# A change to a kernel

A Trainium2 kernel in raw Bass. Each change is traced through the code before it is run; then its result is given, and at the end why.

## The inputs

From the reference program:

~~~python
kernel_name = 'mk_decoder_preln_d2_seqx_r8_9af73f'
~~~

The reference program's inputs, by name, type and shape:

~~~text
x: float32 [64, 64, 128]
ctx_768: float32 [64, 64, 96]
L0_attn_W_in: float32 [512, 128]
L0_attn_conv_w: float32 [256, 1, 4]
L0_attn_conv_b: float32 [256]
L0_attn_W_x: float32 [40, 256]
L0_attn_W_dt: float32 [256, 8]
L0_attn_b_dt: float32 [256]
L0_attn_A_log: float32 [256, 16]
L0_attn_D: float32 [256]
L0_attn_W_out: float32 [128, 256]
L0_xattn_Wq: float32 [128, 128]
L0_xattn_bq: float32 [128]
L0_xattn_Wk: float32 [96, 128]
L0_xattn_bk: float32 [128]
L0_xattn_Wv: float32 [96, 128]
L0_xattn_bv: float32 [128]
L0_xattn_Wo: float32 [128, 128]
L0_xattn_bo: float32 [128]
L0_ffn_Wg: float32 [128, 8]
L0_ffn_W1: float32 [8, 128, 512]
L0_ffn_b1: float32 [8, 512]
L0_ffn_W2: float32 [8, 512, 128]
L0_ffn_b2: float32 [8, 128]
L1_attn_in_proj_weight: float32 [384, 128]
L1_attn_in_proj_bias: float32 [384]
L1_attn_out_proj_weight: float32 [128, 128]
L1_attn_out_proj_bias: float32 [128]
L1_xattn_Wq: float32 [128, 128]
L1_xattn_bq: float32 [128]
L1_xattn_Wk: float32 [96, 128]
L1_xattn_bk: float32 [128]
L1_xattn_Wv: float32 [96, 128]
L1_xattn_bv: float32 [128]
L1_xattn_Wo: float32 [128, 128]
L1_xattn_bo: float32 [128]
L1_ffn_router_w: float32 [8, 128]
L1_ffn_gate_w: float32 [8, 128, 256]
L1_ffn_gate_b: float32 [8, 256]
L1_ffn_up_w: float32 [8, 128, 256]
L1_ffn_up_b: float32 [8, 256]
L1_ffn_down_w: float32 [8, 256, 128]
L1_ffn_down_b: float32 [8, 128]
~~~

## The kernel

This version passes the check below. Parts that the changes do not touch are left out, as marked.

~~~python
import numpy as np
from contextlib import ExitStack
import concourse.bass as bass
from concourse import mybir
BATCH, SEQ, D, DC = 64, 64, 128, 96
TOKENS = BATCH * SEQ
P = 128
GROUP = 512
TILES = GROUP // P
GROUPS = TOKENS // GROUP
EXPERTS = 8
HEADS, HD = 16, 8
# ... lines 13 to 34 left out
def bc(ap, axis, n):
    ap = ap.unsqueeze(axis)
    shape = list(ap.shape)
    shape[axis] = n
    return ap.broadcast_to(shape)
# ... lines 40 to 72 left out
def layer_norm_moments(v, link, ln):
    v.tensor_tensor(ln.sum[:, :], ln.stats[:, :, 1], ln.stats[:, :, 4], ALU.add)
    v.tensor_tensor(ln.diff[:, :], ln.stats[:, :, 1], ln.stats[:, :, 4], ALU.subtract)
# ... lines 76 to 79 left out
def layer_norm_apply(v, x, ln, xn):
    for t in range(TILES):
        ins = v.tensor_scalar(xn[:, t, :], x[:, t, :], ln.mean[:, t:t + 1], ln.rstd[:, t:t + 1],
                              ALU.subtract, ALU.mult)
# ... lines 84 to 91 left out
def mamba_phase(nc, pre, w, src, x):
    N = 16
# ... lines 94 to 100 left out
    CHUNKS = 4
    PER = N // CHUNKS
    DECAYS, DBXS, STATES, SCALED = 3, 4, 3, 3
    HALF = GROUP // 2
    with ExitStack() as ctx:
# ... lines 106 to 121 left out
        xs = m.sb("xs", [P, 3, 2, GROUP])
# ... lines 123 to 125 left out
        e1 = m.sb("e1", [P, 2, GROUP])
        e1p = m.sb("e1p", [P, 2, GROUP])
        lnv = m.sb("lnv", [P, 2, GROUP])
# ... lines 129 to 131 left out
        b_sb = m.sb("b_sb", [P, N, GROUP])
        dbx = m.sb("dbx", [P, DBXS, 2, GROUP])
# ... lines 134 to 148 left out
        xs_psum, zg_ready, xs_ready = m.sem("xs_psum"), m.sem("zg_ready"), m.sem("xs_ready")
        xd_psum, low_ready, c_psum, c_ready = m.sem("xd_psum"), m.sem("low_ready"), m.sem("c_psum"), m.sem("c_ready")
        bc_ready, bc_out = m.sem("bc_ready"), m.sem("bc_out")
        b_in = [m.sem(f"b_in{i}") for i in range(CHUNKS)]
        dt_psum, abs_ready, relu_ready = m.sem("dt_psum"), m.sem("abs_ready"), m.sem("relu_ready")
        soft_link, ln_ready = m.sem("soft_link"), m.sem("ln_ready")
        err_ready, fix_ready, dt_ready, u_ready = m.sem("err_ready"), m.sem("fix_ready"), m.sem("dt_ready"), m.sem("u_ready")
        da_ready, dbx_ready, scan_done = m.sem("da_ready"), m.sem("dbx_ready"), m.sem("scan_done")
# ... lines 157 to 160 left out
        NW = 10
        def xg(g):
            return x[:, g * TILES:(g + 1) * TILES, :]
        def bank(name, g):
            first = {"xT": pM[:, 0, :], "x0": pM[:, 1, :], "x1": pT[:, 0, :, :].rearrange("p a b -> p (a b)"),
                     "xd": pT[:, 1, :, :].rearrange("p a b -> p (a b)"), "dt0": pM[:, 0, :], "dt1": pM[:, 1, :],
                     "c": pY[:, :, :].rearrange("p a b -> p (a b)"),
                     "z0": pT[:, 0, :, :].rearrange("p a b -> p (a b)"),
                     "z1": pT[:, 1, :, :].rearrange("p a b -> p (a b)")}
            side = {"xd": 0, "yB": 1, "dt0": 0, "dt1": 1, "c": 0, "z0": 1, "z1": 0, "xT": 1, "out": 0, "x0": 1, "x1": 0}
            if g == 0 and name in first:
                return first[name]
            if g == 1 and name == "xT":
                return pM[:, 0, :]
            return pM[:, side[name], :]
        @block.sync
        def _(sp):
            def load(g, n, sem):
                sp.dma_start(x[:, g * TILES:(g + n) * TILES, :],
                             src.rearrange("(n p) d -> p n d", p=P)[:, g * TILES:(g + n) * TILES, :]
                             ).then_inc(sem, 16)
            load(0, 1, x_first)
            for buf, name in ((ident, "ident"), (w_in_t, "w_in_t"), (conv_b, "conv_b"), (w_x, "w_x"),
                              (w_dt, "w_dt"), (b_dt, "b_dt"), (a_neg, "a_log"), (d_skip, "d_skip"),
                              (w_out_t, "w_out_t")):
                sp.dma_start(everything(buf), w[name if name == "ident" else f"{pre}_{name}"]).then_inc(w_in, 16)
            sp.dma_start(conv_w, w[pre + "_conv_w"].rearrange("a b c -> (a b c)").partition_broadcast(P)
                         ).then_inc(w_in, 16)
            load(1, GROUPS - 1, x_rest)
            def send_rows(g):
                sp.wait_ge(bc_ready, g + 1)
                sp.dma_start(rows_bc[g % 2], bc_sb[:, :]).then_inc(bc_out, 16)
                sp.wait_ge(bc_out, 16 * (g + 1))
            def load_b(g, i):
                reach(sp, dbx_ready, (g - 1) * N + (i + 1) * PER)
                sp.dma_start(b_sb[:, i * PER:(i + 1) * PER, :],
                             rows_bc[g % 2, i * PER:(i + 1) * PER, :].partition_broadcast(P)).then_inc(b_in[i], 16)
            sp.wait_ge(x_first, 16)
            sp.wait_ge(x_rest, 16)
            for g in range(GROUPS):
                send_rows(g)
                for i in range(CHUNKS):
                    load_b(g, i)
        @block.gpsimd
        def _(pool):
            pool.memset(ln.minus_half[:, :], -0.5).then_inc(consts, 1)
            pool.memset(xnT[:, :, 0:PAD], 0.0).then_inc(consts, 1)
            pool.memset(zeros[:, :], 0.0).then_inc(consts, 1)
            pool.wait_ge(consts, 3)
            def rstd(g):
                pool.wait_ge(var_ready, g + 1)
                pool.tensor_tensor(ln.rstd[:, :], ln.var_eps[:, :], ln.minus_half[:, :],
                                   ALU.pow).then_inc(rstd_ready, 1)
            def normalised(g):
                pool.wait_ge(rstd_ready, g + 1)
                pool.wait_ge(xT_psum, g)
                for t in range(TILES):
                    ins = pool.tensor_scalar(xn[:, t, :], xg(g)[:, t, :], ln.mean[:, t:t + 1], ln.rstd[:, t:t + 1],
                                             ALU.subtract, ALU.mult)
                ins.then_inc(xn_ready, 1)
            def soft_fix(g):
                pool.wait_ge(ln_ready, g + 1)
                pool.wait_ge(err_ready, g + 1)
                pool.tensor_tensor(lnv[:, :, :], lnv[:, :, :], e1[:, :, :], ALU.subtract).then_inc(fix_ready, 1)
            def make_u(g):
                pool.wait_ge(dt_ready, g + 1)
                pool.wait_ge(xs_ready, g + 1)
                pool.tensor_tensor(u[:, g % 2, :, :], dt[:, g % 2, :, :], xs[:, g % 3, :, :],
                                   ALU.mult).then_inc(u_ready, 1)
                pool.wait_ge(u_ready, g + 1)
            def gate(g):
                pool.wait_ge(y_used, g + 1)
                pool.wait_ge(zg_ready, g + 1)
                pool.tensor_tensor(y_sum[:, :, :], y_sum[:, :, :], z[:, g % 2, :, :], ALU.mult).then_inc(y_ready, 1)
            def times_b(k):
                g, n = k // N, k % N
                if n % PER == 0:
                    pool.wait_ge(b_in[n // PER], 16 * (g + 1))
                reach(pool, scan_done, 2 * (k - DBXS + 1))
                pool.tensor_tensor(dbx[:, k % DBXS, :, :], u[:, g % 2, :, :], bc(b_sb[:, n, :], 1, 2),
# ... lines 241 to 251 stand in the diff
                if n == 8 and c >= 1:
                    gate(c - 1)
                if n == 13 and c + 1 < GROUPS:
                    soft_fix(c + 1)
                if n == 15 and c + 1 < GROUPS:
                    make_u(c + 1)
            gate(GROUPS - 1)
        @block.vector
        def _(v):
            v.memset(pA[:, :, :, 0:1], 0.0).then_inc(a_clear, 1)
            v.wait_ge(consts, 3)
            v.wait_ge(x_first, 16)
            link = linker(v, Count(chain, 0))
            def layer_norm(g):
                if g == 1:
                    v.wait_ge(x_rest, 16)
# ... lines 268 to 273 stand in the diff
                layer_norm_apply(v, xg(g), ln, xn).then_inc(xn_ready, 1)
                v.wait_ge(xn_ready, g + 1)
            def rounding_of_1p(g):
                v.wait_ge(soft_link, 2 * g + 2)
                v.scalar_tensor_tensor(e1[:, :, :], e1p[:, :, :], -1.0, e1[:, :, :], ALU.add,
                                       ALU.subtract).then_inc(err_ready, 1)
            def make_dt(g):
                reach(v, da_ready, 2 * (g - 1) * N)
                reach(v, u_ready, g - 1)
                v.wait_ge(fix_ready, g + 1)
                v.wait_ge(relu_ready, 2 * g + 2)
                v.tensor_tensor(dt[:, g % 2, :, :], lnv[:, :, :], relu[:, :, :], ALU.add).then_inc(dt_ready, 1)
            def scan(k, half):
                v.wait_ge(da_ready, 2 * k + half + 1)
                if half == 0:
                    v.wait_ge(dbx_ready, k + 1)
                    reach(v, ta_psum, k - STATES + 1)
                    reach(v, tb_psum, k - STATES + 1)
                v.tensor_tensor_scan(h[:, k % STATES, half, :],
                                     pA[:, (2 * k + half) % DECAYS, :, :].rearrange("p b t -> p (b t)"),
                                     dbx[:, k % DBXS, half, :], 0.0, ALU.mult, ALU.add).then_inc(scan_done, 1)
            def times_c(k):
                g, n = k // N, k % N
                v.wait_ge(tb_psum, k + 1)
                v.wait_ge(c_ready, g + 1)
                reach(v, tb_used, k)
                if n == 0:
                    reach(v, yb_psum, g - 1)
                for t in range(2):
                    c_col = cT[:, g % 2, 2 + t, n:n + 1]
                    if n == 0:
                        ins = v.tensor_scalar(acc[:, g % 2, t, :], pT[:, 1, t, :], c_col, None, ALU.mult)
                    else:
                        ins = v.scalar_tensor_tensor(acc[:, g % 2, t, :], pT[:, 1, t, :], c_col, acc[:, g % 2, t, :],
                                                     ALU.mult, ALU.add)
                ins.then_inc(tb_used, 1)
            def skip_first(g):
                v.wait_ge(y_psum, (g + 1) * N)
                reach(v, o_psum, g)
                for half in range(2):
                    ins = v.scalar_tensor_tensor(y_sum[:, half, 0:HALF], xs[:, g % 3, half, 0:HALF],
                                                 d_skip[:, half:half + 1], pY[:, half, :], ALU.mult, ALU.add)
                ins.then_inc(ya_used, 1)
            def skip_last(g):
                v.wait_ge(yb_psum, g + 1)
                for half in range(2):
                    ins = v.scalar_tensor_tensor(y_sum[:, half, HALF:GROUP], xs[:, g % 3, half, HALF:GROUP],
                                                 d_skip[:, half:half + 1],
                                                 bank("yB", g)[:, half * HALF:(half + 1) * HALF], ALU.mult, ALU.add)
                ins.then_inc(y_used, 1)
            def residual(g):
                v.wait_ge(o_psum, g + 1)
                v.tensor_tensor(xg(g), bank("out", g).rearrange("p (t d) -> p t d", d=D), xg(g),
                                ALU.add).then_inc(o_done, 1)
            layer_norm(0)
            normalised(0)
            v.wait_ge(w_in, 16 * NW)
            v.tensor_tensor(w_taps[:, :, :, :], conv_w.rearrange("p (a b c) -> p a b c", a=TAPS, b=2),
                            bc(w_in_t[:, 0:2, :], 1, TAPS), ALU.mult)
            v.wait_ge(a_exp, 1)
            v.tensor_scalar(a_neg[:, :, :], a_neg[:, :, :], -1.0, None, ALU.mult).then_inc(setup, 1)
            layer_norm(1)
            normalised(1)
            rounding_of_1p(0)
            v.wait_ge(xT_psum, 2)
# ... lines 339 to 345 stand in the diff
                    skip_first(c - 1)
                if k < K:
                    scan(k, 0)
                    scan(k, 1)
                if k >= 1:
                    times_c(k - 1)
                if n == 4 and c >= 1:
                    skip_last(c - 1)
                if n == 12 and c >= 1:
                    residual(c - 1)
                if n == 1 and c + 2 < GROUPS and k < K:
                    layer_norm(c + 2)
                if c + 1 < GROUPS:
                    if n == 8:
                        rounding_of_1p(c + 1)
                    if n == 12:
                        make_dt(c + 1)
            skip_first(GROUPS - 1)
            skip_last(GROUPS - 1)
            residual(GROUPS - 1)
        @block.scalar
        def _(act):
            act.preload_act_table_set(EXP_AND_LN)
            act.wait_ge(w_in, 16 * NW)
            act.activation(a_neg[:, :, :], a_neg[:, :, :], ACT.Exp).then_inc(a_exp, 1)
            act.wait_ge(setup, 1)
            act.wait_ge(consts, 3)
            act.wait_ge(a_clear, 1)
            def copy_xT(g):
                reach(act, z_psum, 2 * g)
                reach(act, xs_psum, 2 * g)
                act.wait_ge(xT_psum, g + 1)
                act.activation(xnT[:, :, PAD:PAD + SEQ], bank("xT", g).rearrange("p (b t) -> p b t", t=SEQ),
                               ACT.Identity).then_inc(xnT_ready, 1)
            def copy_z(g, half):
                reach(act, y_ready, g - 1)
                act.wait_ge(z_psum, 2 * g + half + 1)
                act.activation(z[:, g % 2, half, :], bank(f"z{half}", g), ACT.Identity).then_inc(z_ready, 1)
            def silu_z(g):
                act.wait_ge(z_ready, 2 * g + 2)
                act.activation(z[:, g % 2, :, :], z[:, g % 2, :, :], ACT.Silu).then_inc(zg_ready, 1)
            def silu_x(g):
                reach(act, y_used, g - 2)
                reach(act, u_ready, g - 2)
                for half in range(2):
                    act.wait_ge(xs_psum, 2 * g + half + 1)
                    ins = act.activation(xs[:, g % 3, half, :], bank(f"x{half}", g), ACT.Silu,
                                         bias=conv_b[:, half:half + 1])
                ins.then_inc(xs_ready, 1)
            def copy_rows(g):
                act.wait_ge(xd_psum, g + 1)
                reach(act, dt_psum, 2 * g)
                act.activation(dt_low[:, :], bank("xd", g)[32:32 + RANK, :], ACT.Identity).then_inc(low_ready, 1)
                reach(act, bc_out, 16 * g)
                reach(act, c_psum, g)
                act.activation(bc_sb[:, :], bank("xd", g)[0:32, :], ACT.Identity).then_inc(bc_ready, 1)
            def copy_c(g):
                act.wait_ge(c_psum, g + 1)
                reach(act, tb_used, (g - 1) * N)
                act.activation(cT[:, g % 2, :, :].rearrange("p t n -> p (t n)"), bank("c", g)[:, 0:TILES * N],
                               ACT.Identity).then_inc(c_ready, 1)
                act.wait_ge(c_ready, g + 1)
            def soft_half(g, half):
                reach(act, fix_ready, g)
                reach(act, dt_ready, g)
                act.wait_ge(dt_psum, 2 * g + half + 1)
                act.activation(e1[:, half, :], bank(f"dt{half}", g), ACT.Abs, bias=b_dt[:, half:half + 1]
                               ).then_inc(abs_ready, 1)
                act.activation(relu[:, half, :], bank(f"dt{half}", g), ACT.Relu, bias=b_dt[:, half:half + 1]
                               ).then_inc(relu_ready, 1)
            def soft_exp(g):
                act.wait_ge(abs_ready, 2 * g + 2)
                act.activation(e1[:, :, :], e1[:, :, :], ACT.Exp, scale=-1.0).then_inc(soft_link, 1)
                act.wait_ge(soft_link, 2 * g + 1)
                act.activation(e1p[:, :, :], e1[:, :, :], ACT.Identity, bias=1.0).then_inc(soft_link, 1)
            def logarithm(g):
                act.wait_ge(soft_link, 2 * g + 2)
                act.activation(lnv[:, :, :], e1p[:, :, :], ACT.Ln).then_inc(ln_ready, 1)
            def decay(k, half):
                g, n = k // N, k % N
# ... lines 426 to 447 left out
            for k in range(K + 2):
                c, n = k // N, k % N
                if k < K:
                    if n == 0:
                        act.wait_ge(dt_ready, c + 1)
# ... lines 453 to 482 left out
        def _(pe):
# ... lines 484 to 493 left out
            def project_z(g, half):
                if g == 0:
                    pe.wait_ge(xs_ready, 1)
# ... lines 497 to 516 left out
            def project_bcdt(g):
                pe.wait_ge(xs_ready, g + 1)
                for half in range(2):
                    ins = pe.matmul(bank("xd", g)[0:XD, :], w_x[:, half, :], xs[:, g % 3, half, :], start=(half == 0),
# ... lines 521 to 569 left out
            def turn_sum(g):
                pe.wait_ge(tb_used, (g + 1) * N)
                if g + 2 < GROUPS:
                    pe.wait_ge(xs_ready, g + 3)
# ... lines 574 to 657 left out
def sparse_ffn_phase(nc, pre, w, src, dst, gated):
# ... lines 659 to 668 left out
    with ExitStack() as ctx:
# ... lines 670 to 707 left out
        before = m.sb("before", [1, BLOCKS])
# ... lines 709 to 827 left out
        def _(v):
            link = linker(v, Count(chain, 0))
            def layer_norm(lo, hi):
# ... lines 831 to 834 left out
                v.tensor_tensor(diff[:, lo:hi], stats[:, lo:hi, 1], stats[:, lo:hi, 4], ALU.subtract)
# ... lines 836 to 840 left out
            def normal(g):
                v.wait_ge(rstd_ready, 1 if g == 0 else 2)
                for t in range(TILES):
                    n = g * TILES + t
                    ins = v.tensor_scalar(line[:, g, 0, t, 0:D], x[:, n, :], mean[:, n:n + 1], rstd[:, n:n + 1],
                                          ALU.subtract, ALU.mult)
                ins.then_inc(xn_ready, 1)
            def choose(g):
                v.wait_ge(lg_psum, g + 1)
                lg = bank[:, L0 + g % 2, 0:TPG].rearrange("p (t e) -> p t e", e=E)
                revt = bc(rev[:, :], 1, TILES)
                oh1, oh2 = oh[:, 0, :, :], oh[:, 1, :, :]
                link(v.tensor_reduce(max1[:, :], lg, AX.X, ALU.max))
                link(v.tensor_tensor(lgs[:, g, :, :], lg, bc(max1[:, :], 2, E), ALU.subtract))
                link(v.scalar_tensor_tensor(key1[:, :, :], lgs[:, g, :, :], 0.0, revt, ALU.is_ge, ALU.mult))
                link(v.tensor_reduce(kmax1[:, :], key1[:, :, :], AX.X, ALU.max))
                link(v.tensor_tensor(oh1, key1[:, :, :], bc(kmax1[:, :], 2, E), ALU.is_equal))
                link(v.scalar_tensor_tensor(l2[:, :, :], oh1, -3e38, lgs[:, g, :, :], ALU.mult, ALU.add))
                link(v.tensor_reduce(max2[:, g, :], l2[:, :, :], AX.X, ALU.max))
                link(v.tensor_tensor(key2[:, :, :], l2[:, :, :], bc(max2[:, g, :], 2, E), ALU.is_equal))
                link(v.tensor_tensor(key2[:, :, :], key2[:, :, :], revt, ALU.mult))
                link(v.tensor_reduce(kmax2[:, :], key2[:, :, :], AX.X, ALU.max))
                link(v.tensor_tensor(oh2, key2[:, :, :], bc(kmax2[:, :], 2, E), ALU.is_equal))
# ... lines 864 to 871 left out
            def place(g):
                v.wait_ge(rank_psum, g + 1)
                rank = bank[:, R0 + g % 2, 0:TPG].rearrange("p (t e) -> p t e", e=E)
                link(v.tensor_tensor(full[:, :, :], rank, bc(region[:, :], 1, TILES), ALU.add))
                link(v.tensor_tensor(at[:, :, :, :], oh[:, :, :, :], bc(full[:, :, :], 1, 2), ALU.mult))
# ... lines 877 to 897 left out
            link(v.tensor_tensor(over[:, :, :], bc(count[:, :], 2, 16), bc(plan[0:1, 0:16], 1, E), ALU.is_gt))
            link(v.tensor_reduce(nblk[:, :], over[:, :, :], AX.X, ALU.add))
            link(v.tensor_tensor(upto[:, :, :], plan[0:1, 16:16 + E * E].rearrange("p (a b) -> p a b", b=E),
                                 bc(nblk[:, :], 1, E), ALU.mult))
            link(v.tensor_reduce(incl[:, :], upto[:, :, :], AX.X, ALU.add))
            turn = plan[0:1, 16 + E * E:16 + E * E + BLOCKS]
            link(v.tensor_tensor(past[:, :, :], bc(turn, 2, E), bc(incl[:, :], 1, BLOCKS), ALU.is_ge))
            link(v.tensor_reduce(which[:, :], past[:, :, :], AX.X, ALU.add))
            link(v.tensor_tensor(past[:, :, :], past[:, :, :], bc(nblk[:, :], 1, BLOCKS), ALU.mult))
            link(v.tensor_reduce(before[:, :], past[:, :, :], AX.X, ALU.add))
            link(v.tensor_tensor(before[:, :], turn, before[:, :], ALU.subtract))
# ... lines 909 to 932 left out
            def answer(j):
                v.wait_ge(y_psum, j + 1)
                reach(v, y_out[j % XBUFS], 16 * SUBS * (j // XBUFS))
                v.tensor_tensor(yblk[:, j % XBUFS, :, :],
                                bank[:, Y0 + j % 2, 0:BLOCK].rearrange("p (s d) -> p s d", d=D),
                                bc(wbuf[:, j % WBUFS, W1 + W2 + MM:WCAT], 1, SUBS), ALU.add).then_inc(y_done, 1)
# ... lines 939 to 992 left out
        def _(pe):
# ... lines 994 to 1007 left out
            def ranks(g):
# ... lines 1009 to 1012 left out
                pe.matmul(out, ones_bf[:, :], bc(carry_bf[:, g % 2, :], 1, TILES), start=False, stop=False)
                for t in range(TILES - 1):
                    ins = pe.matmul(out[:, t + 1:TILES, :], ones_bf[:, :],
                                    bc(both[:, g % 2, t, :], 1, TILES - 1 - t), start=False, stop=(t == TILES - 2))
# ... lines 1017 to 1082 left out
def attention_stage(nc, m, pre, w, x, bank, ident, ctxT=None, guarded=False):
# ... lines 1084 to 1113 left out
    on = m.sb("on", [P, 2, TILES, D])
# ... lines 1115 to 1208 left out
    def pool_add_bias(pool, g):
# ... lines 1210 to 1215 left out
        pool.tensor_tensor(xg(g), xg(g), bc(bias[:, :], 1, TILES), ALU.add).then_inc(xb_ready, 1)
# ... lines 1217 to 1221 left out
    def less_max(v, n):
# ... lines 1223 to 1225 left out
        if guarded:
            v.wait_ge(lim_done, n + 1)
            v.scalar_tensor_tensor(out, s, -CLAMP, bc(smax[:, n % 4, :], 2, SEQ), ALU.max,
                                   ALU.subtract).then_inc(s_used, 1)
        else:
            v.wait_ge(max_done, n + 1)
            v.tensor_tensor(out, s, bc(smax[:, n % 4, :], 2, SEQ), ALU.subtract).then_inc(s_used, 1)
# ... lines 1233 to 1235 left out
    def normalise(v, q):
# ... lines 1237 to 1242 left out
        v.tensor_tensor(on[:, g % 2, 2 * k:2 * k + 2, :].rearrange("p t (h d) -> p t h d", d=HD),
                        o[:, :, :, 0:HD], bc(rden[:, :, :], 3, HD), ALU.mult).then_inc(o_used, 1)
    def residual(v, g, link=None):
# ... lines 1246 to 1248 left out
        if guarded:
            link(ins)
            v.wait_ge(mask_ready, 1)
            ins = v.copy_predicated(xg(g).rearrange("p t d -> p (t d)"),
                                    bc(nan_mask[:, 0:1].bitcast(I32)[:, 0], 1, GROUP),
# ... lines 1254 to 1260 left out
    def vector_start(v, link, x_wait):
# ... lines 1262 to 1267 left out
        v.tensor_copy(bv_cols[:, :], bc(bv_col[:, 0], 1, P))
# ... lines 1269 to 1276 left out
    def small_constants(v):
        v.wait_ge(w_in, 16 * NW)
        v.tensor_scalar(bq_scaled[:, :], bq[:, :], SCALE, None, ALU.mult)
        v.tensor_copy(bv_cols[:, :], bc(bv_col[:, 0], 1, P))
        v.tensor_scalar(bk_masked[:, :], mask[:, :], bk[:, 0:1], None, ALU.mult).then_inc(setup, 1)
    def vector_start_guarded(v, link):
# ... lines 1283 to 1289 left out
        for g in range(GROUPS):
            reach(v, xT_psum, g - 1)
            for t in range(TILES):
                n = g * TILES + t
                ins = v.tensor_scalar(on[:, g % 2, t, :], x[:, n, :], ln.mean[:, n:n + 1], ln.rstd[:, n:n + 1],
                                      ALU.subtract, ALU.mult)
# ... lines 1296 to 1611 left out
def dispatch_stage(nc, m, pre, w, att, x, bank, ident, gated):
# ... lines 1613 to 1704 left out
    def pool_normal(pool, g):
# ... lines 1706 to 1711 left out
        for t in range(TILES):
            ins = pool.tensor_scalar(line[:, g % RING, 0, t, 0:D], xg(g)[:, t, :], ln.mean[:, t:t + 1],
                                     ln.rstd[:, t:t + 1], ALU.subtract, ALU.mult)
# ... lines 1715 to 1740 left out
    def logits_read(v, link, g):
# ... lines 1742 to 1744 left out
        v.tensor_tensor(lgs[:, g, :, :], lg, bc(max1[:, :], 2, E), ALU.subtract).then_inc(lg_read, 1)
    st.logits_read = logits_read
    def choose(v, link, g):
        revt = bc(rev[:, :], 1, TILES)
# ... lines 1749 to 1752 left out
        link(v.tensor_tensor(oh1, key1[:, :, :], bc(kmax1[:, :], 2, E), ALU.is_equal))
        link(v.scalar_tensor_tensor(l2[:, :, :], oh1, -3e38, lgs[:, g, :, :], ALU.mult, ALU.add))
        link(v.tensor_reduce(max2[:, g, :], l2[:, :, :], AX.X, ALU.max))
        link(v.tensor_tensor(key2[:, :, :], l2[:, :, :], bc(max2[:, g, :], 2, E), ALU.is_equal))
        link(v.tensor_tensor(key2[:, :, :], key2[:, :, :], revt, ALU.mult))
        link(v.tensor_reduce(kmax2[:, :], key2[:, :, :], AX.X, ALU.max))
        link(v.tensor_tensor(oh2, key2[:, :, :], bc(kmax2[:, :], 2, E), ALU.is_equal))
# ... lines 1760 to 1766 left out
    def place(v, link, g):
# ... lines 1768 to 1772 left out
        v.tensor_tensor(full[:, :, :], rank, bc(region[:, :], 1, TILES), ALU.add).then_inc(rank_read, 1)
        v.wait_ge(rank_read, g + 1)
        link(v.tensor_tensor(at[:, :, :, :], oh[:, :, :, :], bc(full[:, :, :], 1, 2), ALU.mult))
# ... lines 1776 to 1778 left out
    def vector_table(v, link):
        v.scalar_tensor_tensor(tail[:, :], region[0:1, :], FAR, count[:, :], ALU.add, ALU.add).then_inc(tail_ready, 1)
        link(v.tensor_tensor(over[:, :, :], bc(count[:, :], 2, 16), bc(plan[0:1, 0:16], 1, E), ALU.is_gt))
        link(v.tensor_reduce(nblk[:, :], over[:, :, :], AX.X, ALU.add))
        link(v.tensor_tensor(upto[:, :, :], plan[0:1, 16:16 + E * E].rearrange("p (a b) -> p a b", b=E),
                             bc(nblk[:, :], 1, E), ALU.mult))
        link(v.tensor_reduce(incl[:, :], upto[:, :, :], AX.X, ALU.add))
        turn = plan[0:1, 16 + E * E:16 + E * E + BLOCKS]
        link(v.tensor_tensor(past[:, :, :], bc(turn, 2, E), bc(incl[:, :], 1, BLOCKS), ALU.is_ge))
        link(v.tensor_reduce(which[:, :], past[:, :, :], AX.X, ALU.add))
        link(v.tensor_tensor(past[:, :, :], past[:, :, :], bc(nblk[:, :], 1, BLOCKS), ALU.mult))
        link(v.tensor_reduce(earlier[:, :], past[:, :, :], AX.X, ALU.add))
        link(v.tensor_tensor(earlier[:, :], turn, earlier[:, :], ALU.subtract))
# ... lines 1792 to 1833 left out
    def ranks(pe, g):
# ... lines 1835 to 1839 left out
        pe.matmul(out, ones_bf[:, :], bc(carry_bf[:, g % 2, :], 1, TILES), start=False, stop=False)
        for t in range(TILES - 1):
            ins = pe.matmul(out[:, t + 1:TILES, :], ones_bf[:, :],
                            bc(both[:, g % 2, t, :], 1, TILES - 1 - t), start=False, stop=(t == TILES - 2))
# ... lines 1844 to 1871 left out
def expert_stage(nc, m, pre, w, d, x, bank, ident, ya, gated, homes=None):
# ... lines 1873 to 1946 left out
    def answer(v, j):
        v.wait_ge(y_psum, j + 1)
        reach(v, y_out[j % XBUFS], 16 * SUBS * (j // XBUFS))
        v.tensor_tensor(yblk[:, j % XBUFS, :, :],
                        bank[:, Y0 + j % 2, 0:BLOCK].rearrange("p (s d) -> p s d", d=D),
                        bc(wbuf[:, j % WBUFS, W1 + W2 + MM:WCAT], 1, SUBS), ALU.add).then_inc(y_done, 1)
# ... lines 1953 to 2310 left out
~~~

## The check

Each version is built for the chip and then run in the instruction-level simulator with its race detector on. The run must end, and the outputs must be finite and agree with the reference within bounds. A version can fail by a data race, a semaphore race, a deadlock, NaN or inf, wrong values, a read of memory that it has not written, or a refusal by the build. The simulator fills memory that was never written with NaN and refuses most reads of bytes that still belong to an earlier tile.

## Change 1, to the kernel above

~~~diff
--- before.py
+++ after.py
@@ -241,11 +241,12 @@
                                    ALU.mult).then_inc(dbx_ready, 1)
             rstd(0)
             rstd(1)
-            soft_fix(0)
-            make_u(0)
+            pool.wait_ge(b_in[0], 16)
+            pool.wait_ge(dbx_ready, 1)
             for k in range(K):
                 c, n = k // N, k % N
-                times_b(k)
+                if k != 0:
+                    times_b(k)
                 if n == 5 and c + 2 < GROUPS:
                     rstd(c + 2)
                     normalised(c + 2)
@@ -268,6 +269,17 @@
                 reach(v, xn_ready, g)
                 layer_norm_stats(v, link, xg(g), ln)
                 v.tensor_tensor(ln.var_eps[:, :], ln.m2[:, :], ln.dm2[:, :], ALU.add).then_inc(var_ready, 1)
+            def first_products():
+                v.wait_ge(ln_ready, 1)
+                v.wait_ge(err_ready, 1)
+                v.tensor_tensor(lnv[:, :, :], lnv[:, :, :], e1[:, :, :], ALU.subtract).then_inc(fix_ready, 1)
+                make_dt(0)
+                v.wait_ge(dt_ready, 1)
+                v.wait_ge(xs_ready, 1)
+                v.tensor_tensor(u[:, 0, :, :], dt[:, 0, :, :], xs[:, 0, :, :], ALU.mult).then_inc(u_ready, 1)
+                v.wait_ge(u_ready, 1)
+                v.wait_ge(b_in[0], 16)
+                v.tensor_tensor(dbx[:, 0, :, :], u[:, 0, :, :], bc(b_sb[:, 0, :], 1, 2), ALU.mult).then_inc(dbx_ready, 1)
             def normalised(g):
                 reach(v, xT_psum, g)
                 v.wait_ge(rstd_ready, g + 1)
@@ -339,7 +351,7 @@
             v.wait_ge(z_psum, 2)
             v.tensor_copy(xnT[:, :, PAD:PAD + SEQ], bank("xT", 1).rearrange("p (b t) -> p b t", t=SEQ)
                           ).then_inc(xnT_ready, 1)
-            make_dt(0)
+            first_products()
             for k in range(K + 1):
                 c, n = k // N, k % N
                 if n == 2 and c >= 1:
~~~

### Trace

1. The hunks, in order.
- Hunk 1 (gpsimd): `soft_fix(0)` and `make_u(0)` are removed. `pool.wait_ge(b_in[0], 16)` and `pool.wait_ge(dbx_ready, 1)` are added, and `times_b(0)` is skipped. Semaphores: fix_ready, u_ready, dbx_ready, b_in[0]. Buffers: lnv, u slot 0, dbx slot 0.
- Hunk 2 (vector): `first_products()` is defined. It writes lnv, calls `make_dt(0)`, writes u[:, 0] and dbx[:, 0], and increments fix_ready, dt_ready, u_ready and dbx_ready.
- Hunk 3 (vector): `make_dt(0)` becomes `first_products()`, before the k loop.

2. Increment totals. fix_ready used to get one per group from gpsimd; group 0's now comes from vector and groups 1 to 7 from `soft_fix(c + 1)`. u_ready changes the same way. dbx_ready gets its first from vector and those for k = 1 and up from `times_b`. dt_ready still gets one per group, since `make_dt(0)` is called once, inside the new function. All totals are unchanged.

3. Does `first_products` read its operands after they are written? For lnv, `v.wait_ge(ln_ready, 1)` covers the Ln on scalar. e1 is written by vector's own `rounding_of_1p(0)`, and `v.wait_ge(err_ready, 1)` covers that. This wait is needed, because the Trainium skill (VectorE, on DRAIN) says that a same-engine read after write is not made safe by the drain. `make_dt(0)` then waits `fix_ready, 1` for lnv and `relu_ready, 2` for both relu halves, and its two reach targets are negative. The u product waits dt_ready 1 and xs_ready 1. The dbx product waits u_ready 1 and b_in[0] 16. Each chained result has a completion wait before its reader.

4. Operand legality. lnv, e1, dt, xs, u, b_sb and dbx are read or written by gpsimd in the old lines, so all are SBUF. The [P, ...] tiles start at partition 0, so the warning about two inputs in different quadrants does not apply. `bc(b_sb[:, 0, :], 1, 2)` gives [P, 2, 512], matching u[:, 0] and dbx[:, 0]. The lnv subtract is in place, with output and input at the same elements, and `tensor_tensor` has no two-port mode. The formulas, slots (0 % 2, 0 % 3, 0 % 4) and operand order equal those of `soft_fix`, `make_u` and `times_b` at 0. The names `make_dt` and `first_products` are resolved when called, after all the definitions.

5. Can vector now stop for ever at `v.wait_ge(b_in[0], 16)`? That DMA comes from sync after `send_rows(0)`, which needs bc_ready 1 from scalar's `copy_rows(0)`. `load_b(0, 0)` reaches dbx_ready at -12, so it does not wait. Before the change, vector went from `make_dt(0)` into k = 0, where `scan(0, 0)` waited dbx_ready 1, which needed the same b_in[0]. The first loop item, `skip_first`, requires c >= 1, so no vector work that others need lay between them. dt_ready is incremented before the new wait, so scalar's `act.wait_ge(dt_ready, c + 1)` at c = 0 is met. The new wait adds no requirement that was not already there.

6. Can gpsimd stop for ever? It runs rstd(0) and rstd(1), as before, and then waits. Vector reaches `first_products` through layer_norm(1), normalised(1) and `rounding_of_1p(0)`, needing from gpsimd only consts and rstd_ready 1 and 2. All are issued before the gpsimd waits. b_in[0] comes from sync. No cycle forms.

7. Early loop trips on gpsimd. k = 0: no product, and n = 0 matches none of the side jobs. k = 1: n % PER = 1, so there is no b_in wait; the one before the loop covers chunk 0. Its reach target is 2 * (1 - 4 + 1) = -4. It reads u[:, 0]: is that ordered without a u_ready wait on gpsimd? Vector waits u_ready 1 before issuing the dbx product, and that product's increment is what gpsimd waits for. The write is therefore complete. k = 4: slot 0 is rewritten after scan_done 2, both halves of scan 0, and chunk 1 has its own b_in[1] wait.

8. Could dbx_ready be met by the wrong increment? gpsimd cannot issue k = 1 before dbx_ready reaches 1, and only vector supplies that. So 1 is vector's, and 2, 3, 4 are gpsimd's. `scan(0, 0)` waits 1 and `scan(1, 0)` waits 2. `load_b(1, 0)` reaches 4, so it overwrites b_sb rows 0 to 3 only after vector's read of row 0 and gpsimd's of rows 1 to 3. The order closes it.

9. b_in[0] now has two waiters at 16. Its next increment, from `load_b(1, 0)`, needs dbx_ready 4. Vector's wait precedes increment 1 of dbx_ready, and gpsimd's precedes k = 1. Neither can see a mixture of two DMAs, so the DMA page's warning about two in-flight transfers sharing a semaphore is answered here.

10. fix_ready and u_ready with two incrementers. gpsimd's next fix_ready increment is at k = 13, after dbx_ready 1. Vector had by then passed its `fix_ready, 1` wait, because the dbx product follows it. Scalar's `soft_half(1, ...)` reaches fix_ready 1 and dt_ready 1 before overwriting e1 and relu. gpsimd's second increment needs ln_ready 2, which comes downstream of those scalar steps. u_ready's second increment is at k = 15, also after vector's wait for 1. `make_dt(2)` reaches u_ready 1, by then the completed vector product that read dt slot 0.

11. Waits removed with the gpsimd blocks: ln_ready, err_ready, dt_ready, xs_ready and u_ready at 1. Do later gpsimd operations lean on them? `rstd(2)` waits var_ready 3, issued by vector after its group 1 reads of ln.rstd. `normalised(2)` waits rstd_ready 3 and xT_psum 2; its x reads follow vector's x_rest wait through var_ready. `soft_fix(1)` and `make_u(1)` carry their own waits at 2. `gate(0)` waits y_used 1 and zg_ready 1. None needs a removed wait.

12. Middle and last trips. For k = 16, `times_b` waits b_in[0] 32, supplied by `load_b(1, 0)` after dbx_ready 4. At k = 16g the scan count remains 2k and the dbx count k, as before. The last trip, k = K - 1, gives dbx_ready K, which the last scan waits for. xs slot 0 is reused by `silu_x(3)` after u_ready 1 and y_used 1, and u_ready 1 now marks vector's completed read.

13. Weighing. No fault was found. The riskiest new access is gpsimd's read of u[:, 0] at k = 1, whose writer has moved to another engine; `v.wait_ge(u_ready, 1)` before vector's dbx increment, with `pool.wait_ge(dbx_ready, 1)`, closes it. The residual doubt lies in the scalar and tensor lines left out, though the semaphore values they can see keep their old meaning. The forecast is that the version passes.

Verdict before the run: it passes the check (chance of passing: 93 in 100).

### Result

The version passed the check. It also gave the right result on a Trainium2 chip.

## Why change 1 passed

A near version failed with a data race:

~~~text
RaceCondition: Single-core race (core 0)
READ(M_b_sb) without proper synchronization with prior op WRITE(M_b_sb) that updates M_b_in0 to 16, but this READ only waited on M_b_in0 >= 0. The prior op is SDMA packets on HWDGE queue of SP (qSPDynamicHW) engines 0,1,2,3,4,5,6,7,8,9,10,11,12,13,14,15 (#12 on engine 0).
Prior Instruction I-69 :  SP DMACopy wait:S[M_bc_out]>=16 out=[dt.float32@M_b_sb_set:[[8192, 128], [1, 2048]]] in=[dt.float32@M_rows_bc_set:[[0, 128], [1, 2048]]] queue=qSPDynamicHW mode=Copy oob_is_err=True cce_op=AluOpType.bypass single_packet=False ant_dge_precooked=True  update:S[M_b_in0]+=16
[cut]
~~~

From that version to this one:

~~~diff
--- before.py
+++ after.py
@@ -242,5 +242,6 @@
             rstd(0)
             rstd(1)
-            pool.wait_ge(u_ready, 1)
+            pool.wait_ge(b_in[0], 16)
+            pool.wait_ge(dbx_ready, 1)
             for k in range(K):
                 c, n = k // N, k % N
~~~

The moved work could most easily have broken at gpsimd's k = 1. `times_b(1)` reads `b_sb[:, 1, :]`, but `times_b` waits on `b_in[n // PER]` only when `n % PER == 0`. The skipped `times_b(0)` therefore held that engine's only wait for group 0's chunk 0.

The near version had `pool.wait_ge(u_ready, 1)` before the loop. That orders the read of u, but nothing about the DMA. Its message says the read of M_b_sb "only waited on M_b_in0 >= 0", while the SP DMA raises it to 16. The message does not name the reader; it is likely gpsimd's product at k = 1. In the passing kernel before the change, `times_b(0)` protected it. Here `pool.wait_ge(b_in[0], 16)` does.

`pool.wait_ge(dbx_ready, 1)` keeps the shared counter in order: gpsimd cannot raise dbx_ready before vector's product has completed. The same wait covers u, since vector waits `u_ready, 1` before issuing that product. The near version lacked this wait too; its message does not mention it. Either new wait alone was not run.

The deciding rule, that a reader must be ordered after the DMA's completion, as here by its full increment, is in the message and in the Trainium skill's DMA page.

The trace in hindsight. The forecast was right. Steps 7, 8 and 9 decided it: the wait before the loop covers chunk 0 at k = 1, increment 1 of dbx_ready is vector's, and both waiters see b_in[0] at 16 before the next load, which needs dbx_ready 4. The recounted values hold: targets -12 and -4, scan_done 2 at k = 4, b_in[0] 32 at k = 16. Steps 5 and 10 lean on scalar call sites that are left out; the pass settles that doubt for the simulator, and the correct chip result agrees. Step 13 ranked the read of u as riskiest, while the near version's run failed on b_sb, which step 7 had closed.

To carry over. When the first trip of a loop moves to another engine, list every wait inside that trip which later trips relied on, here the once-per-chunk DMA wait, and check that the old engine still meets each. Check too that a counter now raised by two engines has its first increments ordered.
